# A change to a kernel

A Trainium2 kernel in raw Bass. Each change is traced through the code before it is run; then its result is given, and at the end why.

## The inputs

From the reference program:

~~~python
kernel_name = 'mk_gps_d2_gnn_r16_dc8b11'
~~~

The reference program's inputs, by name, type and shape:

~~~text
x: float32 [6250, 256]
src: int32 [106250]
dst: int32 [106250]
edge_attr_4: float32 [106250, 4]
edge_attr_8: float32 [106250, 8]
node_vec1: float32 [6250, 1]
L0_gnn_W: float32 [256, 256]
L0_gnn_att_src: float32 [4, 64]
L0_gnn_att_dst: float32 [4, 64]
L0_gnn_bias: float32 [256]
L0_mix_w_qkv: float32 [256, 768]
L0_mix_b_qkv: float32 [768]
L0_mix_kln_g: float32 [32]
L0_mix_kln_b: float32 [32]
L0_mix_vln_g: float32 [32]
L0_mix_vln_b: float32 [32]
L0_mix_w1: float32 [256, 256]
L0_mix_b1: float32 [256]
L0_mix_w2: float32 [256, 256]
L0_mix_b2: float32 [256]
L0_ffn_Wr: float32 [256, 8]
L0_ffn_br: float32 [8]
L0_ffn_W1: float32 [8, 256, 512]
L0_ffn_b1: float32 [8, 512]
L0_ffn_W2: float32 [8, 512, 256]
L0_ffn_b2: float32 [8, 256]
L0_ffn_gamma: float32 [256]
L0_ffn_beta: float32 [256]
L1_gnn_sc_w0: float32 [64, 64]
L1_gnn_sc_w1: float32 [64, 64]
L1_gnn_lin1_w0: float32 [64, 64]
L1_gnn_lin1_w1: float32 [64, 64]
L1_gnn_fc_w1: float32 [8, 64]
L1_gnn_fc_w2: float32 [64, 256]
L1_gnn_lin2_w00: float32 [64, 64]
L1_gnn_lin2_w01: float32 [64, 64]
L1_gnn_lin2_w10: float32 [64, 64]
L1_gnn_lin2_w11: float32 [64, 64]
L1_mix_Wqkv: float32 [1536, 256]
L1_mix_Wout: float32 [256, 512]
L1_mix_bout: float32 [256]
L1_ffn_attention_mask: float32 [8, 1, 1, 256]
L1_ffn_wr: float32 [256, 1]
L1_ffn_br: float32 [1]
L1_ffn_w1: float32 [256, 1024]
L1_ffn_b1: float32 [1024]
L1_ffn_w2: float32 [1024, 256]
L1_ffn_b2: float32 [256]
~~~

## The kernel

This version passes the check below. Parts that the changes do not touch are left out, as marked.

~~~python
from contextlib import ExitStack, contextmanager
import concourse.bass as bass
from concourse import mybir
F32 = mybir.dt.float32
I32 = mybir.dt.int32
BF16 = mybir.dt.bfloat16
U32 = mybir.dt.uint32
U16 = mybir.dt.uint16
ALU = mybir.AluOpType
ACT = mybir.ActivationFunctionType
AX = mybir.AxisListType
N = 6250
C = 256
R = 125
TILES = N // R
CH = 2 * R
CHUNKS = N // CH
E = 106250
P = 128
GT = 5
GE = P * GT
FULL = E // GE
GROUPS = FULL + 1
TAIL = (E - FULL * GE) // GT
ETILES = GROUPS * GT
SLOTS = 6
AHEAD = 3
W = 64
NPAD = N + W
# ... lines 30 to 40 left out
INV_SQRT3 = 3.0 ** -0.5
# ... lines 42 to 54 left out
def hold(eng, sem, value):
    eng.wait_ge(sem, value)
    eng.nop(nofuse=True)
# ... lines 58 to 70 left out
        last = nc.vector.tensor_scalar(xn[:, t, :], x[:, t, :], rn[:, t, 0:1], rn[:, t, 1:2], ALU.mult, ALU.add)
    return last
def front0(env):
    nc, a, sem, ident, ones, stats = (env[k] for k in ("nc", "a", "sem", "ident", "ones", "stats"))
# ... lines 75 to 80 left out
    with ExitStack() as ctx:
        sb = lambda n, s, d=F32: ctx.enter_context(nc.sbuf_tensor("f0_" + n, s, d))
        pb = lambda n, s: ctx.enter_context(nc.psum_tensor("f0_" + n, s, F32))
# ... lines 84 to 117 left out
        s_w = sem("f0_weights")
# ... lines 119 to 124 left out
        s_T = sem("f0_transposed")
        s_xnT = sem("f0_xnT")
        s_h = sem("f0_h")
# ... lines 128 to 134 left out
        s_acc = sem("f0_accumulated")
# ... lines 136 to 178 left out
        with nc.Block() as block:
# ... lines 180 to 297 left out
            def _(pe):
# ... lines 299 to 325 left out
                def sums(u, s):
                    for t in range(2):
                        i = 2 * u + t
                        pe.wait_ge(s_kvn, i + 1)
                        for g in range(2):
                            nc.tensor.matmul(pS[:, 129 * g:129 * g + 129], kvn[:, t, 258 + 128 * g:386 + 128 * g],
                                             kvn[:, t, 129 * g:129 * g + 129], start=False, stop=False,
                                             skip_group_check=True)
# ... lines 334 to 343 left out
                nc.tensor.matmul(pS[:, 0:258], env["zeros"][0:1, 0:128], env["zeros"][0:1, 0:258], start=True, stop=False,
                                 skip_group_check=True)
                nc.tensor.matmul(pK[:, 0:2], env["zeros"][0:1, 0:128], env["zeros"][0:1, 0:2], start=True, stop=False,
                                 skip_group_check=True)
# ... lines 348 to 372 left out
        with nc.Block() as block:
# ... lines 374 to 384 left out
            def _(pe):
# ... lines 386 to 413 left out
                nc.tensor.transpose(pT[0:8, 1, 0:R], amax[:, :], ident[0:R, 0:R]).then_inc(s_f["amT"], 1)
                pe.wait_ge(s_f["am1"], 1)
                nc.tensor.transpose(pT[0:1, 1, 128:136], am1[:, :], ident[0:8, 0:8]).then_inc(s_f["amr"], 1)
# ... lines 417 to 510 left out
def edge_indices(env):
    nc, a, sem, ident = (env[k] for k in ("nc", "a", "sem", "ident"))
    srcI, dstRel, baseF, spanI = (env[k] for k in ("srcI", "dstRel", "baseF", "spanI"))
    with ExitStack() as ctx:
        sb = lambda n, s, d=F32: ctx.enter_context(nc.sbuf_tensor("ei_" + n, s, d))
# ... lines 516 to 524 left out
        sp_ = sb("sp", [1, GROUPS])
# ... lines 526 to 530 left out
        with nc.Block() as block:
            @block.sync
            def _(sp):
# ... lines 534 to 539 left out
                for i in range(2):
                    sp.dma_start(gd[i, 0:FULL].rearrange("(b q o) -> q b o", q=QB, o=1), gm[:, :, i:i + 1])\
                      .then_inc(s_st, 16)
                    sp.dma_start(gd[i:i + 1, FULL:GROUPS], gmt[:, i:i + 1]).then_inc(s_st, 16)
                sp.wait_ge(s_st, 64)
                sp.dma_start(grow[:, :, :], gd.rearrange("(o i) g -> o i g", o=1)).then_inc(s_row, 16)
                sp.dma_start(gB[:, :], gd[0:1, :].broadcast_to([P, GROUPS])).then_inc(s_row, 16)
                sp.wait_ge(s_row, 32)
            @block.vector
            def _(v):
# ... lines 550 to 570 left out
                nc.vector.tensor_copy(baseF[:, :], grow[:, 0, :])
                nc.vector.tensor_tensor(out=sp_[:, :], in0=grow[:, 1, :], in1=grow[:, 0, :], op=ALU.subtract)
                v.drain()
                nc.vector.tensor_reduce(spanI[:, :], sp_[:, :], AX.X, ALU.max)
                nc.vector.tensor_tensor(out=dstRel[:, :].rearrange("p (g j) -> p g j", j=GT),
                                        in0=dstT[:, :].rearrange("p (g j) -> p g j", j=GT),
                                        in1=gB[:, :].unsqueeze(2).broadcast_to([P, GROUPS, GT]), op=ALU.subtract)
                v.drain()
            @block.tensor
            def _(pe):
                for i in range(2):
                    pe.wait_ge(s_mm if i == 0 else s_cv, 1)
                    for b in range(NB):
                        for j in range(GT):
                            last = nc.tensor.transpose(pt[:, NB * i + b, QB * j:QB * (j + 1)],
# ... lines 586 to 594 stand in the diff
        def _(pool):
            nc.gpsimd.iota(iotaI[:, :], pattern=[[1, W]], base=0, channel_multiplier=0).then_inc(s_i, 1)
        @block.vector
        def _(v):
            for t in zero:
# ... lines 600 to 606 stand in the diff
        one_pass()
# ... lines 608 to 614 stand in the diff
            def _(pool):
                m = len(dma_sems)
# ... lines 617 to 625 stand in the diff
    srcI, baseI = env["srcI"], env["baseI"]
    with ExitStack() as ctx:
        sb = lambda n, s, d=F32: ctx.enter_context(nc.sbuf_tensor("e0_" + n, s, d))
        pb = lambda n, s: ctx.enter_context(nc.psum_tensor("e0_" + n, s, F32))
        ix = sb("ix", [P, SLOTS, GT], I32)
        rows = sb("rows", [P, SLOTS, GT, TAB0])
        dw = sb("dw", [W, SLOTS, 24], BF16)
        oh = sb("oh", [P, SLOTS, GT, W])
        ohT = sb("ohT", [W, 2, GT, P], BF16)
        lg = sb("lg", [P, GT, 8])
        ee = sb("ee", [P, 4, GT, H0])
        msg = sb("msg", [P, 3, GT, TAB0])
        us = sb("us", [128, 2, TAB0])
        eye2 = sb("eye2", [128, W])
        pT = pb("pT", [W, 1024])
        pE = pb("pE", [P, 2, 512])
        pU = pb("pU", [128, 2, 512])
        pF = pb("pF", [128, 2, 512])
        s_gat = env["s_rows"]
        s_dw = [sem(f"e0_dw{i}") for i in range(SLOTS)]
        s_ix, s_oh, s_T, s_ohT, s_E, s_lg, s_ed, s_p, s_msg, s_acc, s_us, s_flip, s_add = (
            sem("e0_" + n) for n in ("ix", "oh", "T", "ohT", "E", "logits", "exponents", "p", "msg", "acc", "copied",
                                     "flip", "added"))
        with nc.Block() as block:
            @block.vector
            def _(v):
                nc.vector.tensor_tensor(out=eye2[:, :], in0=ident[:, 0:W], in1=ident[:, W:2 * W], op=ALU.add)
                v.drain()
        def one_pass():
            with nc.Block() as block:
                @block.gpsimd
                def _(pool):
                    def step(g, s, lo, hi):
                        hold(pool, s_ix, g + 1)
                        for j in range(GT):
                            nc.gpsimd.indirect_dma_start(
                                out=rows[:, s, j, :], out_offset=None, in_=env["tab0"],
                                in_offset=bass.IndirectOffsetOnAxis(ap=ix[:, s, j:j + 1], axis=0))\
                              .then_inc(s_gat[s], 16)
                    sweep(pool, GROUPS, step, SLOTS, AHEAD)
                @block.sync
                def _(sp):
                    def step(g, s, lo, hi):
# ... lines 669 to 671 left out
                        sp.dma_start(dw[:, s, :], env["dst_tab"][bass.ds(base, W), :]).then_inc(s_dw[s], 16)
                    sweep(sp, GROUPS, step, SLOTS, AHEAD)
                @block.scalar
                def _(act):
                    def stage(g, s, lo):
                        if lo >= SLOTS:
                            hold(act, s_msg, g - SLOTS + 1)
                        nc.scalar.copy(ix[:, s, :], srcI[:, bass.ds(g * GT, GT)]).then_inc(s_ix, 1)
# ... lines 680 to 686 left out
                    def copied(g, s, lo):
                        if lo >= 2:
                            hold(act, s_flip, g - 1)
                        hold(act, s_acc, g + 1)
                        nc.scalar.copy(us[:, s % 2, :], pU[:, s % 2, 0:TAB0]).then_inc(s_us, 1)
                    def step(g, s, lo, hi):
# ... lines 693 to 697 left out
                        if hi <= GROUPS - 3:
                            turn(g + 2, (s + 2) % SLOTS, lo + 2)
                        if lo >= 3:
                            hold(act, s_acc, g - 2)
                        hold(act, s_ed, g + 1)
                        nc.scalar.activation(msg[:, s % 3, :, C:TAB0], ee[:, 2 + s % 2, :, :], ACT.Exp).then_inc(s_p, 1)
                        if lo >= 2:
                            copied(g - 2, s, lo - 2)
                        if hi <= GROUPS - 4:
                            stage(g + 3, (s + 3) % SLOTS, lo + 3)
                        if lo == GROUPS - 1:
                            copied(g - 1, s + 1, lo)
                            copied(g, s, lo)
                    sweep(act, GROUPS, step, SLOTS, AHEAD)
                @block.vector
                def _(v):
# ... lines 714 to 720 stand in the diff
                        w = acc[:, :, bass.ds(base, W)]
                        nc.vector.tensor_tensor(out=w, in0=w,
                                                in1=pF[:, s % 2, 0:2 * W].rearrange("p (k n) -> p k n", k=2), op=ALU.add)
                        w = den[:, bass.ds(base, W)]
                        nc.vector.tensor_tensor(out=w, in0=w, in1=pF[0:H0, s % 2, 2 * W:3 * W], op=ALU.add).then_inc(s_add, 1)
                    def exponents(g, s, lo):
                        v.wait_ge(s_gat[s], (g // SLOTS + 1) * 16 * GT)
                        if lo >= 1:
                            v.wait_ge(s_ed, g)
# ... lines 730 to 734 left out
                        nc.vector.tensor_tensor(out=ee[:, 0, :, :], in0=rows[:, s, :, C:C + H0], in1=lg[:, :, 0:H0],
# ... lines 736 to 747 left out
                    def messages(g, s, lo):
                        v.wait_ge(s_p, g + 1)
                        nc.vector.tensor_tensor(
# ... lines 751 to 753 left out
                          .then_inc(s_msg, 1)
# ... lines 755 to 773 left out
                def _(pe):
                    def turn(g, s, lo):
# ... lines 776 to 780 left out
                        last.then_inc(s_T, 1)
# ... lines 782 to 790 left out
                    def sums(g, s, lo):
                        pe.wait_ge(s_msg, g + 1)
                        if lo >= 2:
                            pe.wait_ge(s_us, g - 1)
# ... lines 795 to 798 left out
                        last.then_inc(s_acc, 1)
                    def flip(g, s, lo):
                        pe.wait_ge(s_us, g + 1)
                        if lo >= 2:
                            pe.wait_ge(s_add, g - 1)
                        for k in range(2):
                            nc.tensor.matmul(pF[:, s % 2, k * W:k * W + W], us[:, s % 2, 128 * k:128 * k + 128],
                                             eye2[:, :], start=True, stop=True)
                        nc.tensor.matmul(pF[0:H0, s % 2, 2 * W:3 * W], us[:, s % 2, C:TAB0], eye2[:, :],
                                         start=True, stop=True).then_inc(s_flip, 1)
                    def step(g, s, lo, hi):
# ... lines 810 to 813 left out
                        if hi <= GROUPS - 3:
# ... lines 815 to 817 left out
                        if lo >= 3:
                            flip(g - 3, s + 1, lo - 3)
                        if hi <= GROUPS - 2:
                            logits(g + 1, (s + 1) % SLOTS, lo + 1)
                        if lo == GROUPS - 1:
                            sums(g - 1, (s - 1) % SLOTS, lo - 1)
                            flip(g - 2, s, lo)
                            sums(g, s, lo)
# ... lines 826 to 832 stand in the diff
def back0(env, acc, den):
    nc, a, sem, ident, ones, stats = (env[k] for k in ("nc", "a", "sem", "ident", "ones", "stats"))
    cv = env["chunk_view"]
    g0, g0b, pself = env["g0"], env["g0b"], env["pself"]
    x_v, tab_v, x1_v = cv(env["x_in"]), cv(env["tab0"]), cv(env["x_d"][0])
    with ExitStack() as ctx:
        sb = lambda n, s, d=F32: ctx.enter_context(nc.sbuf_tensor("b0_" + n, s, d))
        pb = lambda n, s: ctx.enter_context(nc.psum_tensor("b0_" + n, s, F32))
# ... lines 841 to 845 left out
        us = sb("us", [128, 2, 2, CH])
        ds_ = sb("ds", [H0, 2, CH])
# ... lines 848 to 859 left out
        pU, pN, pH, pO, pT = (pb("pU", [R, 2, 512]), pb("pN", [R, 512]), pb("pH", [128, 512]), pb("pO", [R, 2, 512]),
                              pb("pT", [128, 512]))
        pSum = pb("pSum", [128, 512])
        s_w, s_z = sem("b0_weights"), sem("b0_consts")
# ... lines 864 to 866 left out
        s_us, s_U, s_H, s_g, s_O, s_x1, s_var, s_rstd, s_rn, s_xn1, s_T, s_xT, s_dn, s_rd, s_sum, s_sc, s_xx = (
            sem("b0_" + n) for n in ("sums", "U", "H", "gelu", "O", "x1", "var", "rstd", "scales", "xn1", "T", "xT", "den",
# ... lines 869 to 888 left out
        with nc.Block() as block:
            @block.sync
            def _(sp):
                def load(u, s):
                    rows_dma(sp, xt[:, s, :, :], x_v[u], s_ld[s])
                    rows_dma(sp, ht[:, s, :, :], tab_v[u], s_ld[s])
                    sp.dma_start(xnT[:, s, :, :], env["xnT_d"][0][:, :, bass.ds(u * CH, CH)]).then_inc(s_ld[s], 16)
                def store(u, s):
# ... lines 897 to 899 left out
                    sp.dma_start(env["xnT_d"][1][:, :, bass.ds(u * CH, CH)], xT[:, s, :, :]).then_inc(s_sx[s], 16)
# ... lines 901 to 916 left out
            def _(act):
                def pick(u, s, lo):
# ... lines 919 to 921 left out
                    nc.scalar.copy(ds_[:, s, :], den[:, bass.ds(u * CH, CH)]).then_inc(s_us, 1)
# ... lines 923 to 939 left out
                def turn(u, s, lo):
# ... lines 941 to 943 left out
                    nc.scalar.copy(xT[:, s, :, :], pT[:, 0:2 * CH].rearrange("p (k n) -> p k n", k=2)).then_inc(s_xT, 1)
# ... lines 945 to 974 left out
            def _(v):
                def scales(u, s, lo):
                    if lo >= 2:
                        v.wait_ge(s_xx, u - 1)
                    nc.vector.tensor_copy(sc[:, s, :, :], sc_all[:, bass.ds(u * 2, 2), :]).then_inc(s_sc, 1)
# ... lines 980 to 985 left out
                def step(u, s, lo, hi):
# ... lines 987 to 992 left out
                    nc.vector.tensor_tensor(out=dn[:, :, :], in0=pN[:, 0:2 * H0].rearrange("p (t h) -> p t h", t=2),
                                            in1=pself[:, bass.ds(u * 2, 2), :], op=ALU.add).then_inc(s_dn, 1)
# ... lines 995 to 1026 left out
            def _(pe):
                def front(u, s, lo):
                    pe.wait_ge(s_us, u + 1)
# ... lines 1030 to 1082 left out
                nc.tensor.matmul(pSum[:, 0:2], env["zeros"][0:1, 0:128], env["zeros"][0:1, 0:2], start=True, stop=False,
                                 skip_group_check=True)
# ... lines 1085 to 1091 left out
def ffn0(env):
    nc, a, sem, ident, ones, stats = (env[k] for k in ("nc", "a", "sem", "ident", "ones", "stats"))
# ... lines 1094 to 1096 left out
    with ExitStack() as ctx:
        sb = lambda n, s, d=F32: ctx.enter_context(nc.sbuf_tensor("m_" + n, s, d))
        pb = lambda n, s: ctx.enter_context(nc.psum_tensor("m_" + n, s, F32))
# ... lines 1100 to 1123 left out
        s_w, s_l, s_act, s_l2, s_e, s_wb = (sem("m_" + n) for n in ("weights", "logits", "exp", "l2", "experts", "wB"))
# ... lines 1125 to 1127 left out
        s_H, s_g, s_O, s_Or, s_x2, s_var, s_rstd, s_xn2, s_T, s_xT = (
            sem("m_" + n) for n in ("H", "gelu", "O", "Oread", "x2", "var", "rstd", "xn2", "T", "xT"))
        with nc.Block() as block:
            @block.sync
            def _(sp):
# ... lines 1133 to 1138 left out
                for j in range(2):
                    e = sp.value_load(ei[0:1, j:j + 1], min_val=0, max_val=E8 - 1)
                    ix = bass.ds(e, 1)
# ... lines 1142 to 1354 left out
def front1(env):
    nc, a, sem, ident, ones = (env[k] for k in ("nc", "a", "sem", "ident", "ones"))
# ... lines 1357 to 1360 left out
    with ExitStack() as ctx:
        sb = lambda n, s, d=F32: ctx.enter_context(nc.sbuf_tensor("f1_" + n, s, d))
# ... lines 1363 to 1380 left out
        pb = lambda n, s: ctx.enter_context(nc.psum_tensor("f1_" + n, s, F32))
        pA, pKV, pY, pS = pb("pA", [128, 2, 512]), pb("pKV", [128, 4, 512]), pb("pY", [R, 512]), pb("pS", [128, 512])
        s_w, s_kvw, s_c, s_t, s_tc, s_m = (sem("f1_" + n) for n in ("weights", "kvweights", "consts", "T", "Tc", "mask"))
        s_ld = [sem("f1_load0"), sem("f1_load1")]
        s_st = [sem("f1_store0"), sem("f1_store1")]
        s_kv, s_sq, s_ss, s_sd, s_kvn, s_acc, s_Y, s_row = (
            sem("f1_" + n) for n in ("kv", "sq", "ss", "sd", "kvn", "acc", "Y", "rows"))
# ... lines 1388 to 1444 left out
        with nc.Block() as block:
            @block.sync
            def _(sp):
# ... lines 1448 to 1450 left out
                def step(u, s, lo, hi):
                    if lo >= 2:
                        sp.wait_ge(s_kv, (u - 1) * 4)
                    sp.dma_start(xnT[:, s, :, :], env["xnT_d"][2][:, :, bass.ds(u * CH, CH)]).then_inc(s_ld[s], 16)
# ... lines 1455 to 1462 left out
            def _(pe):
                def sums(u, t):
                    i = u * 2 + t
                    pe.wait_ge(s_kvn, 2 * i + 2)
                    for g in range(4):
                        last = nc.tensor.matmul(pS[:, 128 * g:128 * g + 128], kvn[:, t, HID + 128 * g:HID + 128 * g + 128],
                                                kvn[:, t, 128 * g:128 * g + 128], start=False, stop=False,
                                                skip_group_check=True)
                    last.then_inc(s_acc, 1)
# ... lines 1472 to 1494 left out
                nc.tensor.matmul(pS[:, :], env["zeros"][0:1, 0:128], env["zeros"][0:1, :], start=True, stop=False,
                                 skip_group_check=True)
# ... lines 1497 to 1521 left out
            def _(v):
                def normalize(u, h, lo):
# ... lines 1524 to 1527 left out
                    if lo >= 1:
                        v.wait_ge(s_acc, u * 2 + t - 1)
                    nc.vector.tensor_tensor(
                        out=kvn[:, t, HID * b:HID * b + HID].rearrange("p (h d) -> p h d", d=64),
                        in0=pKV[0:R, h, :].rearrange("p (h d) -> p h d", d=64),
                        in1=ri[:, b, :].unsqueeze(2).broadcast_to([R, 8, 64]), op=ALU.mult).then_inc(s_kvn, 1)
# ... lines 1534 to 1571 left out
def vector_rows():
    runs = []
    for c in range(3):
        for k in range(2):
            us = [u for u in range(64) if (64 + 3 * u + c) // 128 == k]
            runs.append((k, (64 + 3 * us[0] + c) % 128, c, us[0], len(us)))
    return runs
def edges1(env, z):
    nc, a, sem, ident = (env[k] for k in ("nc", "a", "sem", "ident"))
    srcI, baseI = env["srcI"], env["baseI"]
    PAIRS = (GT + 1) // 2
    with ExitStack() as ctx:
        sb = lambda n, s, d=F32: ctx.enter_context(nc.sbuf_tensor("e1_" + n, s, d))
        pb = lambda n, s: ctx.enter_context(nc.psum_tensor("e1_" + n, s, F32))
        ix = sb("ix", [P, SLOTS, GT], I32)
        rows = sb("rows", [P, 3, GT, C])
        es = sb("es", [P, SLOTS, GT, 8])
        ea = sb("ea", [P, SLOTS, GT, 4])
        esT = sb("esT", [8 * GT, 2, P])
# ... lines 1591 to 1608 stand in the diff
            @block.gpsimd
            def _(pool):
                nc.gpsimd.memset(w1[:, :, :], 0.0)
                nc.gpsimd.memset(w2[:, :, :], 0.0)
                for t in (env["b1_sc"], env["b1_lin2"]):
                    nc.gpsimd.memset(t[:, :, :], 0.0)
                pool.drain().then_inc(s_wz, 1)
            @block.sync
            def _(sp):
# ... lines 1618 to 1635 left out
        def one_pass():
            with nc.Block() as block:
                @block.gpsimd
                def _(pool):
                    def step(g, s, lo, hi):
                        hold(pool, s_ix, g + 1)
                        for j in range(GT):
                            nc.gpsimd.indirect_dma_start(
                                out=rows[:, s % 3, j, :], out_offset=None, in_=env["tab1"],
                                in_offset=bass.IndirectOffsetOnAxis(ap=ix[:, s, j:j + 1], axis=0))\
                              .then_inc(s_gat[s], 16)
                    sweep(pool, GROUPS, step, SLOTS, AHEAD)
                @block.sync
                def _(sp):
                    def step(g, s, lo, hi):
                        if lo >= SLOTS:
                            sp.wait_ge(s_T, g - SLOTS + 1)
                            sp.wait_ge(s_oh, g - SLOTS + 1)
                        n, e8, e4 = (TAIL, es_t, ea_t) if lo == GROUPS - 1 else (P, es_v[g], ea_v[g])
                        sp.dma_start(es[0:n, s, :, :].rearrange("p j f -> p (j f)"), e8).then_inc(s_es[s], 16)
                        sp.dma_start(ea[0:n, s, :, :].rearrange("p j f -> p (j f)"), e4).then_inc(s_es[s], 16)
                    sweep(sp, GROUPS, step, SLOTS, AHEAD)
                @block.scalar
                def _(act):
                    def stage(g, s, lo):
                        if lo >= 3:
                            hold(act, s_msg, PAIRS * (g - 2))
                        nc.scalar.copy(ix[:, s, :], srcI[:, bass.ds(g * GT, GT)]).then_inc(s_ix, 1)
                    def front(g, s, lo):
                        if lo >= 2:
                            hold(act, s_F, g - 1)
                        hold(act, s_T, g + 1)
                        nc.scalar.copy(esT[:, s % 2, :], pT).then_inc(s_esT, 1)
                        if lo >= 2:
                            hold(act, s_W, PAIRS * (g - 1))
                        hold(act, s_F, g + 1)
# ... lines 1672 to 1682 stand in the diff
                                stage(i, i, i)
                            front(0, 0, 0)
                        if lo >= 1 and hi <= GROUPS - 3:
# ... lines 1686 to 1738 stand in the diff
                    sweep(v, GROUPS, step, SLOTS, AHEAD)
                @block.tensor
                def _(pe):
                    def front(g, s, lo):
                        if lo >= 1:
                            pe.wait_ge(s_h, g)
                        hold(pe, s_es[s], (g // SLOTS + 1) * 32)
                        nc.tensor.transpose(pT, es[:, s, :, :].rearrange("p j f -> p (j f)"), ident[:, :])\
                          .then_inc(s_T, 1)
                    def first(g, s):
                        hold(pe, s_esT, g + 1)
                        for i in range(PAIRS):
                            last = nc.tensor.matmul(pH[:, P * i:P * (i + 1)], w1[:, i, :], esT[:, s % 2, :],
                                                    start=True, stop=True)
                        last.then_inc(s_F, 1)
                    def second(g, s, lo):
                        pe.wait_ge(s_h, g + 1)
                        for j in range(GT):
                            if lo >= 1 and j % 2 == 0:
                                pe.wait_ge(s_msg, (g - 1) * PAIRS + j // 2 + 1)
                            last = nc.tensor.matmul(pW[:, j // 2, 256 * (j % 2):256 * (j % 2) + 256],
                                                    hT[:, s % 2, j // 2, :], w2[:, j % 2, :], start=True, stop=True)
                            if j % 2 or j == GT - 1:
                                last.then_inc(s_W, 1)
                    def sums(g, s, lo):
# ... lines 1764 to 1789 stand in the diff
                            first(0, 0)
                        if hi <= GROUPS - 2:
                            front(g + 1, (s + 1) % SLOTS, lo + 1)
                        second(g, s, lo)
                        if hi <= GROUPS - 2:
# ... lines 1795 to 1809 stand in the diff
    for r in range(2):
        for i, n in enumerate(("L1_gnn_lin2_w10", "L1_gnn_lin2_w11")):
# ... lines 1812 to 1818 stand in the diff
def back1(env, z):
    nc, a, sem, ident, stats, attr = (env[k] for k in ("nc", "a", "sem", "ident", "stats", "attr"))
    cv = env["chunk_view"]
    x2_v, xn_v, out_v = cv(env["x_d"][1]), cv(env["xn3"]), cv(env["out"])
    wsel = env["wsel"]
    INV2 = 128.0 ** -0.5
    with ExitStack() as ctx:
        sb = lambda n, s, d=F32: ctx.enter_context(nc.sbuf_tensor("b1_" + n, s, d))
        pb = lambda n, s: ctx.enter_context(nc.psum_tensor("b1_" + n, s, F32))
        sc_w, lin2, w1011 = env["b1_sc"], env["b1_lin2"], env["b1_w1011"]
# ... lines 1829 to 1842 left out
        pA, pB = pb("pA", [R, 2, 512]), pb("pB", [R, 2, 512])
        s_w = sem("b1_weights")
# ... lines 1845 to 1849 left out
        with nc.Block() as block:
            @block.gpsimd
            def _(pool):
                nc.gpsimd.memset(mhalf[:, :], -0.5)
                pool.drain()
            @block.sync
            def _(sp):
                sp.dma_start(bout[:, :], row_bc(a["L1_mix_bout"], R)).then_inc(s_w, 16)
                sp.dma_start(wr[:, :], a["L1_ffn_wr"].rearrange("k o -> o k").broadcast_to([R, C])).then_inc(s_w, 16)
                sp.dma_start(br[:, :], a["L1_ffn_br"].rearrange("(o n) -> o n", o=1).broadcast_to([R, 1])).then_inc(s_w, 16)
                sp.wait_ge(s_w, 48)
# ... lines 1861 to 1874 stand in the diff
            def _(sp):
                def load(u, s):
                    rows_dma(sp, xt[:, s, :, :], x2_v[u], s_ld[s])
                    sp.dma_start(xnT[:, s, :, :], env["xnT_d"][2][:, :, bass.ds(u * CH, CH)]).then_inc(s_ld[s], 16)
                def store(u, s):
                    sp.wait_ge(s_y, u + 1)
                    rows_dma(sp, out_v[u], yy[:, s, :, :], s_st[s])
                    rows_dma(sp, xn_v[u], xn[:, s, :, :], s_st[s])
# ... lines 1883 to 1902 left out
            def _(act):
                def pick(u, s, lo):
                    if lo >= 2:
                        hold(act, s_A, u - 1)
                    nc.scalar.copy(zs[:, s, :, :], z[:, :, bass.ds(u * CH, CH)]).then_inc(s_zs, 1)
# ... lines 1908 to 1971 left out
def ffn1(env):
    nc, a, sem, ident, ones, wsel = (env[k] for k in ("nc", "a", "sem", "ident", "ones", "wsel"))
# ... lines 1974 to 1980 left out
    with ExitStack() as ctx:
        sb = lambda n, s, d=F32: ctx.enter_context(nc.sbuf_tensor("o_" + n, s, d))
        pb = lambda n, s: ctx.enter_context(nc.psum_tensor("o_" + n, s, F32))
# ... lines 1984 to 1987 left out
        before = sb("before", [R, R])
# ... lines 1989 to 1991 left out
        neg, flip, off = sb("neg", [R, TILES]), sb("flip", [R, TILES]), sb("off", [R, 2, TILES])
# ... lines 1993 to 1999 left out
        last_ = sb("last", [R, 1 + TILES])
# ... lines 2001 to 2009 left out
        pI, pF = sb("p_i", [R, 1], I32), sb("p_f", [R, 1])
# ... lines 2011 to 2016 left out
        ix = sb("ix", [R, 4, 2], I32)
# ... lines 2018 to 2025 left out
        s_w, s_rung, s_cnt, s_tot, s_A, s_B = (sem("o_" + n) for n in ("weights", "rungs", "counts", "totals", "onehots",
                                                                      "gathered"))
        s_gat, s_sc = env["s_rows"][0:4], env["s_rows"][4:6]
        s_ix, s_T, s_xT, s_H, s_g, s_O, s_y, s_o = (
            sem("o_" + n) for n in ("ix", "T", "xT", "H", "gelu", "O", "y", "out"))
# ... lines 2031 to 2193 left out
        with nc.Block() as block:
# ... lines 2195 to 2218 left out
            def _(act):
# ... lines 2220 to 2226 left out
                def copied(u, s, lo):
                    if lo >= 4:
                        hold(act, s_o, u - 3)
                    hold(act, s_O, u + 1)
                    n = C * tiles(lo)
                    nc.scalar.copy(yo[:, s, :, :].rearrange("p t c -> p (t c)")[:, 0:n], pO[:, s % 2, 0:n])\
                      .then_inc(s_y, 1)
# ... lines 2234 to 2330 left out
        def sem(name):
            used.append(ctx.enter_context(nc.semaphore(name)))
            return used[-1]
        env["sem"] = sem
# ... lines 2335 to 2340 left out
def gps_kernel(nc, a, out):
# ... lines 2342 to 2345 left out
    with nc.allow_non_contiguous_dma(reason="bias columns and rows of a strided weight"), ExitStack() as ctx:
        sb = lambda n, s, d=F32: ctx.enter_context(nc.sbuf_tensor(n, s, d))
        env = dict(
# ... lines 2349 to 2356 left out
            ident=sb("ident", [128, 128]), ones=sb("ones", [128, 128]), zeros=sb("zeros", [1, 512]),
            stats=sb("stats", [R, TILES, 2]),
            spanI=sb("span", [1, 1], I32),
# ... lines 2360 to 2363 left out
            dstRel=sb("dst_rel", [P, ETILES]),
            baseF=sb("base_f", [1, GROUPS]), baseI=sb("base", [1, GROUPS], I32),
            iotaI=sb("iota_i", [P, W], I32), iotaW=sb("iota", [P, W]))
        env["s_rows"] = [ctx.enter_context(nc.semaphore(f"edge_rows{i}")) for i in range(SLOTS)]
        ident, ones, zeros = env["ident"], env["ones"], env["zeros"]
        with phase(env):
            s_zero = env["sem"]("const_zeroed")
# ... lines 2371 to 2384 left out
        with ExitStack() as first:
            acc = first.enter_context(nc.sbuf_tensor("sum0", [128, 2, NPAD], F32))
# ... lines 2387 to 2397 left out
            z = second.enter_context(nc.sbuf_tensor("sum1", [128, 4, NPAD], F32))
# ... lines 2399 to 2422 left out
~~~

## The check

Each version is built for the chip and then run in the instruction-level simulator with its race detector on. The run must end, and the outputs must be finite and agree with the reference within bounds. A version can fail by a data race, a semaphore race, a deadlock, NaN or inf, wrong values, a read of memory that it has not written, or a refusal by the build. The simulator fills memory that was never written with NaN and refuses most reads of bytes that still belong to an earlier tile. The race detector takes semaphore waits and drains, with what follows from them, as order. Queue order serves between TensorE's matmuls and transposes, except in the row-tile case below; on another engine it does not order a compute instruction's write after an earlier compute instruction's read, whatever the distance. It also counts as data races, when nothing orders them, two engines on one PSUM bank and 32-partition quadrant, reads included; two matmuls from different row tiles of one tiling mode into one bank and quadrant; and two Pool instructions in which different Q7 cores both read or both write the same 16 partitions, the cores being counted from each operand's start partition. A wait on an engine's compute instruction covers its earlier compute instructions. Most reads of SBUF or PSUM bytes last written under another tensor's name are refused, padding included.

## Change 1, to the kernel above

~~~diff
--- before.py
+++ after.py
@@ -586,9 +586,9 @@
                                                        stf[:, i, b, :].rearrange("q (p j) -> q p j", j=GT)[:, :, j],
                                                        ident[0:QB, 0:QB])
                         last.then_inc(s_t, 1)
-def edge_passes(env, layer, zero, one_pass, dma_sems, sems):
+def edge_passes(env, layer, iotaW, zero, one_pass, dma_sems, sems):
     nc, sem = env["nc"], env["sem"]
-    iotaI, iotaW, baseI, baseF, spanI = (env[k] for k in ("iotaI", "iotaW", "baseI", "baseF", "spanI"))
+    iotaI, baseI, baseF, spanI = (env[k] for k in ("iotaI", "baseI", "baseF", "spanI"))
     s_i = sem(f"window_iota{layer}")
     with nc.Block() as block:
         @block.gpsimd
@@ -600,7 +600,7 @@
                 nc.vector.memset(t, 0.0)
             nc.vector.tensor_copy(baseI[:, :], baseF[:, :])
             v.wait_ge(s_i, 1)
-            nc.vector.tensor_copy(iotaW[:, :], iotaI[:, :])
+            nc.vector.tensor_copy(iotaW, iotaI[:, :])
             v.drain()
     span = nc.values_load(spanI[0:1, 0:1], min_val=0, max_val=N - 1)
     with nc.Fori(0, span + 1, W):
@@ -608,7 +608,7 @@
         with nc.Block() as block:
             @block.vector
             def _(v):
-                nc.vector.tensor_scalar(iotaW[:, :], iotaW[:, :], float(W), None, ALU.add)
+                nc.vector.tensor_scalar(iotaW, iotaW, float(W), None, ALU.add)
                 nc.vector.tensor_scalar(baseI[:, :], baseI[:, :], float(W), float(N), ALU.add, ALU.min)
                 v.drain()
             @block.gpsimd
@@ -617,9 +617,9 @@
                 nc.gpsimd.inc_swdge_sem(dma_sems, [-(-(GROUPS - i) // m) * GT * 16 for i in range(m)], mode="sub")
                 for s in sems:
                     pool.sem_clear(s)
-def one_hots(nc, env, out, g):
+def one_hots(nc, env, iota, out, g):
     return nc.vector.tensor_tensor(
-        out=out, in0=env["iotaW"][:, :].unsqueeze(1).broadcast_to([P, GT, W]),
+        out=out, in0=iota.unsqueeze(1).broadcast_to([P, GT, W]),
         in1=env["dstRel"][:, bass.ds(g * GT, GT)].unsqueeze(2).broadcast_to([P, GT, W]), op=ALU.is_equal)
 def edges0(env, acc, den):
     nc, sem, ident = (env[k] for k in ("nc", "sem", "ident"))
@@ -714,7 +714,7 @@
                     def hots(g, s, lo):
                         if lo >= SLOTS:
                             v.wait_ge(s_acc, g - SLOTS + 1)
-                        one_hots(nc, env, oh[:, s, :, :], g).then_inc(s_oh, 1)
+                        one_hots(nc, env, env["iotaW"][:, :], oh[:, s, :, :], g).then_inc(s_oh, 1)
                     def add(g, s):
                         base = v.value_load(baseI[0:1, bass.ds(g, 1)], min_val=0, max_val=N)
                         v.wait_ge(s_flip, g + 1)
@@ -826,7 +826,7 @@
                             flip(g - 1, s + 1, lo)
                             flip(g, s, lo)
                     sweep(pe, GROUPS, step, SLOTS, AHEAD)
-        edge_passes(env, 0, [acc[:, :, :], den[:, :]], one_pass, s_gat,
+        edge_passes(env, 0, env["iotaW"][:, :], [acc[:, :, :], den[:, :]], one_pass, s_gat,
                     s_dw + [s_ix, s_oh, s_T, s_ohT, s_E, s_lg, s_ed, s_p, s_msg, s_acc, s_us, s_flip, s_add])
 def row_bc(ap, parts):
     return ap.rearrange("(o n) -> o n", o=1).broadcast_to([parts, ap.shape[0]])
@@ -1591,18 +1591,17 @@
         w1 = sb("w1", [8 * GT, PAIRS, 128])
         w2 = sb("w2", [128, 2, C])
         hT = sb("hT", [128, 2, PAIRS, P])
-        ohu = sb("ohu", [P, GT, W])
         oh = sb("oh", [P, 2, GT, 4, W])
         msg = sb("msg", [P, 2, GT, 8, 64])
-        us = sb("us", [128, 2, 512])
         pH = pb("pH", [128, 512])
         pT = pH[0:8 * GT, P * PAIRS:P * (PAIRS + 1)]
-        pW, pU, pF = pb("pW", [P, 3, 512]), pb("pU", [128, 2, 512]), pb("pF", [128, 2, 512])
+        pW, pU, pI = pb("pW", [P, 3, 512]), pb("pU", [128, 2, 512]), pb("pI", [P, 512])
+        iota = pI[:, 0:W]
         s_wt, s_wz = sem("e1_weights"), sem("e1_zeroed")
         s_gat = env["s_rows"]
         s_es = [sem(f"e1_es{i}") for i in range(SLOTS)]
-        s_ix, s_T, s_esT, s_F, s_h, s_W, s_msg, s_oh, s_acc, s_us, s_flip, s_add = (
-            sem("e1_" + n) for n in ("ix", "T", "esT", "F", "silu", "W", "msg", "oh", "acc", "copied", "flip", "added"))
+        s_ix, s_T, s_esT, s_F, s_h, s_W, s_msg, s_oh, s_acc, s_add = (
+            sem("e1_" + n) for n in ("ix", "T", "esT", "F", "silu", "W", "msg", "oh", "acc", "added"))
         SILU_NORM = 1.679
         blk = lambda s, j, i: msg[:, s, j, :, :].rearrange("p b c -> p (b c)")[:, 64 * i:64 * i + 64]
         with nc.Block() as block:
@@ -1672,11 +1671,6 @@
                         nc.scalar.activation(hT[:, s % 2, :, :],
                                              pH[:, 0:128 * PAIRS].rearrange("p (i e) -> p i e", e=128)[:, :, 0:P],
                                              ACT.Silu, scale=8.0 ** -0.5).then_inc(s_h, 1)
-                    def copied(g, s, lo):
-                        if lo >= 2:
-                            hold(act, s_flip, g - 1)
-                        hold(act, s_acc, g + 1)
-                        nc.scalar.copy(us[:, s % 2, :], pU[:, s % 2, :]).then_inc(s_us, 1)
                     def step(g, s, lo, hi):
                         if lo == 0:
                             for i in range(3):
@@ -1686,53 +1680,43 @@
                             stage(g + 2, (s + 2) % SLOTS, lo + 2)
                         if hi <= GROUPS - 2:
                             front(g + 1, (s + 1) % SLOTS, lo + 1)
-                        if lo >= 1:
-                            copied(g - 1, s + 1, lo - 1)
-                        if lo == GROUPS - 1:
-                            copied(g, s, lo)
                     sweep(act, GROUPS, step, SLOTS, AHEAD)
                 @block.vector
                 def _(v):
                     def add(g, s):
                         base = v.value_load(baseI[0:1, bass.ds(g, 1)], min_val=0, max_val=N)
-                        v.wait_ge(s_flip, g + 1)
+                        v.wait_ge(s_acc, g + 1)
                         w = z[:, :, bass.ds(base, W)]
-                        f = pF[:, s % 2, :].rearrange("p (k h n) -> p k h n", k=4, h=2)
-                        nc.vector.tensor_tensor(out=w, in0=w, in1=f[:, :, 0, :], op=ALU.add)
-                        v.drain()
-                        nc.vector.tensor_tensor(out=w, in0=w, in1=f[:, :, 1, :], op=ALU.add).then_inc(s_add, 1)
+                        nc.vector.tensor_tensor(out=w, in0=w, in1=pU[:, s % 2, 0:4 * W].rearrange("p (k n) -> p k n", k=4),
+                                                op=ALU.add).then_inc(s_add, 1)
                     def step(g, s, lo, hi):
-                        if lo >= 1:
-                            v.wait_ge(s_oh, g)
-                        one_hots(nc, env, ohu[:, :, :], g)
-                        v.drain()
                         if lo >= 2:
-                            v.wait_ge(s_acc, g - 1)
+                            add(g - 2, s)
                         v.wait_ge(s_es[s], (g // SLOTS + 1) * 32)
-                        nc.vector.tensor_tensor(
-                            out=oh[:, s % 2, :, :, :], in0=ohu[:, :, :].unsqueeze(2).broadcast_to([P, GT, 4, W]),
-                            in1=ea[:, s, :, :].unsqueeze(3).broadcast_to([P, GT, 4, W]), op=ALU.mult)\
-                          .then_inc(s_oh, 1)
+                        for j in range(GT):
+                            last = nc.vector.scalar_tensor_tensor(
+                                out=oh[:, s % 2, j, :, :], in0=iota.unsqueeze(1).broadcast_to([P, 4, W]),
+                                scalar=env["dstRel"][:, bass.ds(g * GT + j, 1)],
+                                in1=ea[:, s, j, :].unsqueeze(2).broadcast_to([P, 4, W]),
+                                op0=ALU.is_equal, op1=ALU.mult)
+                        last.then_inc(s_oh, 1)
                         v.wait_ge(s_gat[s], (g // SLOTS + 1) * 16 * GT)
-                        for j in range(GT):
-                            if j % 2 == 0:
-                                v.wait_ge(s_W, g * PAIRS + j // 2 + 1)
-                            wj = pW[:, j // 2, 256 * (j % 2):256 * (j % 2) + 256]
-                            wa = wj.rearrange("p (b q c) -> p b q c", b=2, q=2)
-                            m = msg[:, s % 2, j, :, :].rearrange("p (b q) c -> p b q c", b=2)
-                            nc.vector.tensor_tensor(out=m[:, :, 0, :], in0=wa[:, :, 0, :],
-                                                    in1=rows[:, s % 3, j, 0:64].unsqueeze(1).broadcast_to([P, 2, 64]),
-                                                    op=ALU.mult)
-                            last = nc.vector.tensor_tensor(
-                                out=m[:, :, 1:4, :], in0=wa[:, :, 1:2, :].broadcast_to([P, 2, 3, 64]),
-                                in1=rows[:, s % 3, j, 64:256].rearrange("p (q c) -> p q c", q=3).unsqueeze(1)
-                                .broadcast_to([P, 2, 3, 64]), op=ALU.mult)
-                            if j % 2 or j == GT - 1:
-                                last.then_inc(s_msg, 1)
-                        if lo >= 3:
-                            add(g - 3, s + 1)
+                        for i in range(PAIRS):
+                            n = min(2, GT - 2 * i)
+                            js = slice(2 * i, 2 * i + n)
+                            v.wait_ge(s_W, g * PAIRS + i + 1)
+                            wa = pW[:, i, 0:256 * n].rearrange("p (j b q c) -> p j b q c", j=n, b=2, q=2)
+                            m = msg[:, s % 2, js, :, :].rearrange("p j (b q) c -> p j b q c", b=2)
+                            x0 = rows[:, s % 3, js, 0:64].unsqueeze(2).broadcast_to([P, n, 2, 64])
+                            nc.vector.tensor_tensor(out=m[:, :, :, 0, :], in0=wa[:, :, :, 0, :], in1=x0, op=ALU.mult)
+                            for j in range(n):
+                                last = nc.vector.tensor_tensor(
+                                    out=m[:, j, :, 1:4, :], in0=wa[:, j, :, 1:2, :].broadcast_to([P, 2, 3, 64]),
+                                    in1=rows[:, s % 3, 2 * i + j, 64:256].rearrange("p (q c) -> p q c", q=3).unsqueeze(1)
+                                    .broadcast_to([P, 2, 3, 64]), op=ALU.mult)
+                            last.then_inc(s_msg, 1)
                         if lo == GROUPS - 1:
-                            for i in (2, 1, 0):
+                            for i in (1, 0):
                                 v.drain()
                                 add(g - i, s + i)
                             v.drain()
@@ -1764,26 +1748,20 @@
                         pe.wait_ge(s_msg, (g + 1) * PAIRS)
                         pe.wait_ge(s_oh, g + 1)
                         if lo >= 2:
-                            hold(pe, s_us, g - 1)
-                        for pair in range(0, GT, 2):
-                            for c in range(4):
-                                for j in range(pair, min(pair + 2, GT)):
-                                    h = W * (j % 2 if j < GT - 1 else c in (1, 2))
-                                    m = msg[:, s % 2, j, :, :]
-                                    u8 = pU[h:h + W, s % 2, :].rearrange("p (b c) -> p b c", b=8)
-                                    last = nc.tensor.matmul(
-                                        u8[:, 0:4, :] if c == 0 else u8[:, 3 + c:8:4 - c, :], oh[:, s % 2, j, c, :],
-                                        m[:, 0:4, :] if c == 0 else m[:, 4:5 + c:c, :],
-                                        start=pair + c == 0, stop=j == GT - 1 and c >= 2, skip_group_check=True)
+                            pe.wait_ge(s_add, g - 1)
+                        def job(j, b, c, q, k, w, first):
+                            return nc.tensor.matmul(pU[q:q + 64, s % 2, k * W:k * W + w * W], msg[:, s % 2, j, b, :],
+                                                    oh[:, s % 2, j, c:c + w, :].rearrange("p c n -> p (c n)"),
+                                                    start=first, stop=j == GT - 1, skip_group_check=True)
+                        for j in range(GT):
+                            job(j, 0, 0, 0, 0, 1, j == 0)
+                            job(j, 1, 0, 64, 1, 1, j == 0)
+                            job(j, 4, 1, 0, 1, 3, False)
+                            for c in range(1, 4):
+                                job(j, 4 + c, c, 64, 0, 1, False)
+                            for c in range(1, 3):
+                                last = job(j, 1 + c, 0, 64, 1 + c, 1, False)
                         last.then_inc(s_acc, 1)
-                    def flip(g, s, lo):
-                        pe.wait_ge(s_us, g + 1)
-                        if lo >= 2:
-                            pe.wait_ge(s_add, g - 1)
-                        for k in range(4):
-                            last = nc.tensor.transpose(pF[:, s % 2, 128 * k:128 * k + 128],
-                                                       us[:, s % 2, 128 * k:128 * k + 128], ident[:, :])
-                        last.then_inc(s_flip, 1)
                     def step(g, s, lo, hi):
                         if lo == 0:
                             front(0, 0, 0)
@@ -1795,15 +1773,11 @@
                             first(g + 1, s + 1)
                         if lo >= 1:
                             sums(g - 1, s + 1, lo - 1)
-                        if lo >= 2:
-                            flip(g - 2, s, lo - 2)
                         if lo == GROUPS - 1:
-                            flip(g - 1, s + 1, lo)
                             sums(g, s, lo)
-                            flip(g, s, lo)
                     sweep(pe, GROUPS, step, SLOTS, AHEAD)
-        edge_passes(env, 1, [z[:, :, :]], one_pass, s_gat,
-                    s_es + [s_ix, s_T, s_esT, s_F, s_h, s_W, s_msg, s_oh, s_acc, s_us, s_flip, s_add])
+        edge_passes(env, 1, iota, [z[:, :, :]], one_pass, s_gat,
+                    s_es + [s_ix, s_T, s_esT, s_F, s_h, s_W, s_msg, s_oh, s_acc, s_add])
 def back1_loads(env, sp):
     a, s_w = env["a"], env["s_b1w"]
     sc_w, lin2, w1011 = env["b1_sc"], env["b1_lin2"], env["b1_w1011"]
@@ -1812,7 +1786,7 @@
             sp.dma_start(w1011[64 * r:64 * r + 64, i, :], a[n]).then_inc(s_w, 16)
     sp.dma_start(sc_w[0:64, 0, 0:64], a["L1_gnn_sc_w0"]).then_inc(s_w, 16)
     sp.dma_start(lin2[0:64, 0, 0:64], a["L1_gnn_lin2_w00"]).then_inc(s_w, 16)
-    sp.dma_start(lin2[64:128, 3, 0:64], a["L1_gnn_lin2_w01"]).then_inc(s_w, 16)
+    sp.dma_start(lin2[64:128, 0, 0:64], a["L1_gnn_lin2_w01"]).then_inc(s_w, 16)
     for k, p, c, u, n in vector_rows():
         sp.dma_start(sc_w[p:p + 3 * (n - 1) + 1:3, k, 64 + c:64 + 3 * 63 + c + 1:3],
                      a["L1_gnn_sc_w1"][u:u + n, :]).then_inc(s_w, 16)
@@ -1861,14 +1835,14 @@
             @block.vector
             def _(v):
                 v.wait_ge(env["s_b1w"], 16 * (7 + len(vector_rows())))
-                for (b, p), w, c in zip(((0, 64), (1, 0), (1, 64), (2, 0), (2, 64), (3, 0)), (1, 1, 1, 0, 0, 0),
+                for (b, p), w, c in zip(((1, 64), (2, 64), (3, 64), (1, 0), (2, 0), (3, 0)), (1, 1, 1, 0, 0, 0),
                                         (0, 1, 2) * 2):
                     nc.vector.tensor_copy(vec(lin2, b)[p:p + 64, :, c], w1011[p:p + 64, w, :])
                 v.drain()
                 nc.vector.tensor_scalar(sc_w[:, :, :], sc_w[:, :, :], SIN8 / 8.0, None, ALU.mult)
                 nc.vector.tensor_scalar(lin2[:, :, :], lin2[:, :, :], COS8 * INV2 * 20.0 ** -0.5, None, ALU.mult)
                 v.drain()
-                nc.vector.tensor_scalar(lin2[64:128, 3, :], lin2[64:128, 3, :], INV_SQRT3, None, ALU.mult)
+                nc.vector.tensor_scalar(lin2[64:128, 0, :], lin2[64:128, 0, :], INV_SQRT3, None, ALU.mult)
                 v.drain()
         with nc.Block() as block:
             @block.sync
~~~

### Trace

**Step 1. Inventory.**
- `edge_passes` and `one_hots` take the iota as an argument. Layer 0 still passes `env["iotaW"][:, :]`.
- The `edges1` buffers lose `ohu`, `us` and `pF`, and gain `pI` [P, 512] in PSUM with `iota = pI[:, 0:W]`. `s_us` and `s_flip` go.
- ScalarE loses `copied`.
- VectorE: `add` waits on `s_acc`, reads `pU[:, s % 2, 0:256]`, and moves to the head of the step as `add(g - 2, s)`. The self wait on `s_oh`, `one_hots(ohu)` and its drain go. Five `scalar_tensor_tensor` build `oh`. The products are regrouped by pairs.
- TensorE: `sums` swaps its operands and writes `pU` transposed. `flip` goes.
- The semaphore clear list loses two names. `lin2` blocks move in `back1_loads` and `back1`.

**Step 2. PSUM space and the iota.**
Banks are pH 1, pW 3, pU 2, pI 1, so 7 of 8. `nc.vector.tensor_copy(iotaW, iotaI[:, :])` writes fp32 to PSUM, which the PSUM page allows for 4-byte dtypes, and writes it under the name pI before any read. Only VectorE touches that bank. The increment by W sits in its own Block with a drain. Space and first write close.

**Step 3. The new `scalar_tensor_tensor`.**
in0 is iota broadcast to [P, 4, 64] in PSUM, in1 is `ea[:, s, j, :]` broadcast to [P, 4, 64] in SBUF, and the scalar is one dstRel column. There is one PSUM tensor input, and every operand starts at partition 0. The PSUM page permits one tensor from PSUM. The result (iota == dst) * ea matches the old two steps. `s_oh` still rises once a step, with `last` covering the earlier four.

**Step 4. Accumulation in `sums`.**
For j=0, `job(0,0,0,0,0,1,True)` clears the bits of quadrants 0 and 1 of the bank. `job(0,1,0,64,1,1,True)` clears quadrants 2 and 3 and sets columns 64:128. Then `job(0,4,1,0,1,3,False)` writes columns 64:256 of partitions 0:64, whose bits are clear, so it overwrites. For c=1 the write to columns 0:64 of partitions 64:128 overwrites, and c=2 and c=3 add to it. Columns 128:192 and 192:256 take blocks 2 and 3. No later start clears a live group. All matmuls use all 128 rows, so there are no differing row tiles.

**Step 5. Block layout against the weights.**
Chunk 0 holds block 0 low and the dot product high, matching w00 and `lin2[64:128, 0, 0:64]` with INV_SQRT3. Chunks 1, 2, 3 high hold blocks 1, 2, 3, matching (1,64), (2,64), (3,64) with w=1. Chunks 1, 2, 3 low hold block 4 with c=1..3, matching (1,0), (2,0), (3,0) with w=0. Values agree.

**Step 6. Products.**
For i=0 and i=1, n=2. For i=2, n=1 and js is slice(4,5). The q=0 product has shape [P, n, 2, 64] and the others [P, 2, 3, 64]. `s_msg` rises three times a step, so `PAIRS` counts hold.

**Step 7. `oh`, `msg` and `pU` reuse.**
At step g=8 (s=2), `add(6, 2)` waits `s_acc` >= 7, which means sums(6) is complete. sums(6) read `oh[0]` and `msg[0]`, so overwriting them is ordered. sums(8) writes `pU[0]` after `s_add` >= 7, which is add(6). The banks alternate, so VectorE and TensorE do not meet in one. These are ordered.

**Step 8. Can it deadlock?**
VectorE step 8 needs sums(6), which TensorE issues in its step 7 after second(7) and first(8). second(7) needs messages of step 6, and sums(6) needs the messages and `oh` of step 6 and `s_add` >= 5, which is add(4) in VectorE step 6. All lie behind VectorE step 8. At the tail, sums(g) needs add(g-2), issued at the head of the last step. No cycle appears.

**Step 9. Are successive updates of `z` ordered?**
`add(5)` is issued at the head of step 7, `add(6)` at the head of step 8. Both read and write `z[:, :, bass.ds(base, W)]`. There are 106250 edges over 6250 nodes, 17 per node, so a group of 640 edges advances by about 38 nodes when sorted by destination. Windows of 64 columns then overlap.

The old step began with `v.wait_ge(s_oh, g)` and had `v.drain()` after `one_hots`. That drain stood between the add ending one step and the add of the next. Both lines are removed. What remains between add(5) and add(6) is this:
- `s_es` for group 7: sync's wait for that slot is on `s_oh` >= 2, long past.
- `s_gat` for group 7: its stage waits `s_msg` >= 18, messages of step 5, before add(5).
- `s_W` for group 7: second(7) waits `s_msg` up to 6*3+3 = 21, messages of step 6, also before add(5) in the VectorE queue.
- `s_acc` >= 7: sums(6) waits `s_msg` >= 21, `s_oh` >= 7 (step 6) and `s_add` >= 5 (add(4)).

**Step 10. Could another route cover add(5)?**
It raises `s_add` to 6. The TensorE wait for 6 is in sums(7), whose `s_acc` = 8 is only awaited by add(7). The increments of step 7 after add(5) are `s_oh` = 8 and `s_msg` = 22..24. Their waiters are second(8), sums(7), sync's group 13 and ScalarE's stage(10) (`s_msg` >= 24), and VectorE awaits none of their products before add(6). ScalarE's front(8), feeding first(8), waits on `s_F`, `s_T` and `s_W` <= 21 only. So order reaches add(4), not add(5).

The value load from `baseI` is no completion wait for an earlier vector write. The tail itself places `v.drain()` before each `add`, which the steady steps lack. The body of `sweep` is not printed, but the printed `step` holds no drain outside that tail.

**Step 11. What the pair violates.**
add(6) writes columns that add(5) read, and reads columns that add(5) wrote. The check does not let VectorE queue order cover a write after an earlier read, however many instructions lie between. The VectorE page adds that its per-op DRAIN does not make a same-engine read-after-write safe. The thirteen or so instructions between make stale values unlikely, so the numbers would probably be right. The detector would still report the pair, from add(0) in step 2 against add(1) in step 3.

**Step 12. Weighing.**
Layout, bits, space, operand rules and semaphore counts all close. The one open place is the unordered pair on `z` between consecutive adds, present on every schedule once the drain and the self wait are gone. The forecast is a data race on `z` (`sum1`) within VectorE. The remaining doubt is whether the unseen `sweep` inserts order at each step.

Verdict before the run: it fails with a data race (chance of passing: 12 in 100).

### Result

The version failed with a data race.

~~~text
RaceCondition: Single-core race (core 0)
READ(sum1) without proper synchronization with prior op WRITE(sum1) which is DVE instruction #3466, but this READ is only synchronized with DVE instructions through #3465.
Prior Instruction I-8345 : DVE TensorTensor out=[dt.float32@sum1_set:R[DVE_tmp_8348][[25256, 128], [6314, 4], [1, 64]]] in=[dt.float32@sum1_set:R[DVE_tmp_8348][[25256, 128], [6314, 4], [1, 64]], dt.float32@e1_pU_set:[[1024, 128], [1, 256]]] op=AluOpType.add  update:S[e1_added]++1
Current Instruction I-8378 : DVE TensorTensor out=[dt.float32@sum1_set:R[DVE_tmp_8381][[25256, 128], [6314, 4], [1, 64]]] in=[dt.float32@sum1_set:R[DVE_tmp_8381][[25256, 128], [6314, 4], [1, 64]], dt.float32@e1_pU_set+512:[[1024, 128], [1, 256]]] op=AluOpType.add  update:S[e1_added]++1
~~~

## Trying a fix

Steps 9 to 11 found this. I-8345 and I-8378 are consecutive `add` calls on `sum1`, reading `e1_pU` at 0 and +512; order reaches #3465, not #3466. A repair must complete the previous add first; a drain before the steady `add` does so, as the tail already does.

~~~diff
--- before.py
+++ after.py
@@ -1692,4 +1692,5 @@
                     def step(g, s, lo, hi):
                         if lo >= 2:
+                            v.drain()
                             add(g - 2, s)
                         v.wait_ge(s_es[s], (g // SLOTS + 1) * 32)
~~~

Every steady `add` now follows a drain issued after the previous `add`, so both the read and the write of `z` are ordered, and the tail keeps its own drains. The drain waits only for earlier VectorE work, so it closes no cycle and changes no semaphore count. The remaining risk is a second fault that this first report hid, in the transposed PSUM sums, the left-out `sweep` or the moved `lin2` blocks. Steps 4, 5 and 7 speak against one. Chance of passing: 87 in 100.

The patched version passed the check.

The run confirms that a drain between steady adds removes the reported race and that no second fault shows in the simulator; the patched version was not run on a chip. The patch cures the fault. It keeps the whole change, but waits for the previous step's products as well as the previous `add`, which is more than the reported pair needs. The printed tail needs no further mend.

## Why change 1 failed

The deciding rule comes from the check: queue order on VectorE does not order a write after an earlier read, and a read after an earlier write likewise needs a wait or a drain. Before the change, `v.drain()` after `one_hots(nc, env, ohu[:, :, :], g)` separated one step's `add` from the next.

On a chip, thirteen VectorE instructions lie between two steady adds. The Trainium skill's VectorE page measured that one intervening DVE op removes the stale read, so likely only the checker objects (not run). That is a measurement, not a guarantee.

The trace in hindsight. Steps 9 and 10 decided it: the removed drain, then the waits traced only as far as `add(4)`.

Step 9 is false in one place: "its stage waits `s_msg` >= 18, messages of step 5". For group 7, `hold(act, s_msg, PAIRS * (g - 2))` gives 3 * 5 = 15, the messages of step 4. That is earlier still, so the conclusion stands.

Recounted and right: `s_oh` >= 2, `s_msg` up to 21, `s_add` >= 5 and the increments 22..24.

Steps 10 and 12 left the body of `sweep` open; the message settles that it supplies no order here. The patched version, which adds only the drain, also bears out the steps that closed bits, layout and space, in the simulator.

To carry over. When a change removes a drain or a wait, or moves a read-modify-write, on an engine other than TensorE, check that each update is still ordered after the completion of the previous one that touches the same bytes, by following every remaining wait and drain to the last instruction it covers.
